# A change to a kernel

A Trainium2 kernel in Tile. Each change is traced through the code before it is run; then its result is given, and at the end why.

## The inputs

From the reference program:

~~~python
kernel_name = 'mk_pixart_seq_d2_seqx_r4_3214d6'
~~~

The reference program's inputs, by name, type and shape:

~~~text
x: float32 [32, 128, 256]
cond_1024: float32 [32, 256]
ctx_1024: float32 [32, 128, 256]
mask_BxS2_bf0: bool [32, 128]
L0_xcond_ada_w: float32 [256, 1536]
L0_xcond_ada_b: float32 [1536]
L0_xcond_qkv_w: float32 [256, 768]
L0_xcond_qkv_b: float32 [768]
L0_xcond_sa_proj_w: float32 [256, 256]
L0_xcond_sa_proj_b: float32 [256]
L0_xcond_q_w: float32 [256, 256]
L0_xcond_q_b: float32 [256]
L0_xcond_kv_w: float32 [256, 512]
L0_xcond_kv_b: float32 [512]
L0_xcond_ca_proj_w: float32 [256, 256]
L0_xcond_ca_proj_b: float32 [256]
L0_xcond_fc1_w: float32 [256, 1024]
L0_xcond_fc1_b: float32 [1024]
L0_xcond_fc2_w: float32 [1024, 256]
L0_xcond_fc2_b: float32 [256]
L1_xcond_ln1_w: float32 [512, 256]
L1_xcond_ln1_b: float32 [512]
L1_xcond_ln2_w: float32 [512, 256]
L1_xcond_ln2_b: float32 [512]
L1_xcond_ln3_w: float32 [512, 256]
L1_xcond_ln3_b: float32 [512]
L1_xcond_qkv_w: float32 [768, 256]
L1_xcond_sa_out_w: float32 [256, 256]
L1_xcond_q_w: float32 [256, 256]
L1_xcond_k_w: float32 [256, 256]
L1_xcond_v_w: float32 [256, 256]
L1_xcond_ca_out_w: float32 [256, 256]
L1_xcond_ffn_w1: float32 [1024, 256]
L1_xcond_ffn_b1: float32 [1024]
L1_xcond_ffn_w2: float32 [256, 1024]
L1_xcond_ffn_b2: float32 [256]
~~~

## The kernel

This version passes the check below. Lines that stand in the diff are not repeated here, as marked.

~~~python
from contextlib import ExitStack
import numpy as np
import concourse.bass as bass
import concourse.tile as tile
from concourse import mybir
from concourse._compat import with_exitstack
from concourse.masks import make_identity
F32 = mybir.dt.float32
U8 = mybir.dt.uint8
AF = mybir.ActivationFunctionType
ALU = mybir.AluOpType
AX = mybir.AxisListType
PSUM = bass.MemoryType.PSUM
P = 128
B, S, D, H, HD, DF = 32, 128, 256, 16, 16, 1024
KC = D // P
FC = DF // P
GB = 2
GT = GB * S
# ... lines 20 to 26 stand in the diff
class Clock:
# ... lines 28 to 34 stand in the diff
            took *= self.PACE
        end = max(ready + self.HOP, self.free[engine]) + took
        self.free[engine] = end
        return end + self.DRAIN if engine == "pe" else end
    def act(self, ready, took, table=None):
        if table and table != self.table:
            took += self.TABLE
            self.table = table
        return self.run("act", ready, took)
    def dma(self, ready, took=2.3):
        self.free["sp"] = max(ready + self.HOP, self.free["sp"]) + 0.06
# ... lines 46 to 54 stand in the diff
        self.waiting = []
    def spawn(self, gen, owner):
        self.step([gen, None, owner])
    def step(self, task):
        task[1] = next(task[0], None)
        if task[1] is not None:
            self.waiting.append(task)
    def order(self, task, start):
        rank = task[1][2]
        return (rank, task[2].group, start)
    def run(self):
        while self.waiting:
            def start(task):
                ready, kinds, _ = task[1]
                return max(ready() if callable(ready) else ready, self.clock.slot(kinds))
            now = self.clock.free["pe"] + 0.05
            task = min(self.waiting, key=lambda t: (0,) + self.order(t, start(t)) if start(t) <= now else (1, start(t)))
            assert start(task) < NEVER
            self.waiting.remove(task)
            self.step(task)
class Stream:
# ... lines 76 to 92 stand in the diff
        self.there = [0.0, NEVER]
    def used(self):
        self.left -= 1
        if self.left == 0:
            self.there[1] = self.load()
@with_exitstack
def two_blocks(ctx: ExitStack, tc: tile.TileContext, a: dict, out: bass.AP):
    nc = tc.nc
    def pool(name, bufs, **kw):
        return ctx.enter_context(tc.tile_pool(name=name, bufs=bufs, **kw))
    const = pool("const", 1)
    dram = pool("dram", 1, space=bass.MemoryType.DRAM)
    dram2 = pool("dram2", 2 * NS, space=bass.MemoryType.DRAM)
    ps_sc = pool("ps_sc", 1, space=PSUM)
# ... lines 107 to 115 stand in the diff
    def mm(shape, name):
        return ps_mm.tile(shape, F32, tag="mm", name=name)
    def load(t, name, eng=None):
        (eng or nc.sync).dma_start(out=t, in_=a[name].rearrange("(c p) n -> p c n", p=P))
        return clock.dma(clock.free["pe"], 6.0)
    def weight(rows, cols, uses, *names):
        t = const.tile([P, rows // P, cols], F32, name=f"w_{names[0]}")
        def second():
            n = cols // len(names)
            for i, name in enumerate(names):
                end = load(t[:, :, i * n:(i + 1) * n], f"L1_xcond_{name}")
            return end
        return Weight(t, uses, second)
    w_qkv = weight(D, 3 * D, 3, "qkv_w")
    w_sa = weight(D, D, 1, "sa_out_w")
    w_q = weight(D, D, 1, "q_w")
    w_kv = weight(D, 2 * D, 2, "k_w", "v_w")
    w_ca = weight(D, D, 1, "ca_out_w")
    w_fc1 = weight(D, DF, FC, "ffn_w1")
    w_fc2 = weight(DF, D, 1, "ffn_w2")
    ident = const.tile([P, P], F32, name="ident")
    make_identity(nc, ident)
    neg_half = const.tile([P, GB], F32, name="neg_half")
    nc.gpsimd.memset(neg_half, -0.5)
    rows = const.tile([P, C + 1], F32, name="rows")
    nc.sync.dma_start(out=rows, in_=a["rows"])
# ... lines 142 to 154 stand in the diff
        n = a[name].shape[0] // P
        nc.scalar.dma_start(out=flat[at:at + n, :], in_=a[name].rearrange("(c p) -> c p", p=P))
        vectors[name] = (at, at + n)
        at += n
    n_vectors = at
    cols = const.tile([P, n_vectors], F32, name="cols")
    vectors = {name: cols[:, lo:hi] for name, (lo, hi) in vectors.items()}
    c_ada = vectors["L0_xcond_ada_b"]
    c_ln = [vectors[f"L1_xcond_ln{i}_b"] for i in (1, 2, 3)]
    c_qkv = vectors["L0_xcond_qkv_b"]
    c_q = vectors["L0_xcond_q_b"]
# ... lines 166 to 177 stand in the diff
    nc.scalar.dma_start(out=ada_hi, in_=src[:, :, 4 * D:])
# ... lines 179 to 185 stand in the diff
    load(w_q.t, "L0_xcond_q_w")
    load(w_ca.t, "L0_xcond_ca_proj_w")
    def load_rows(name, src, n=P):
        t = const.tile([n, D], F32, name=f"r_{name}")
        nc.sync.dma_start(out=t, in_=src.partition_broadcast(n))
        return t
    gbias = {name: load_rows(f"gate_{name}", a["L0_xcond_ada_b"][at:at + D], B)
             for name, at in (("sa", 2 * D), ("ff", 5 * D))}
    r_sa = load_rows("sa", a["L0_xcond_sa_proj_b"])
    r_ca = load_rows("ca", a["L0_xcond_ca_proj_b"])
    r_fc2 = load_rows("fc2", a["L0_xcond_fc2_b"])
    r_f2 = load_rows("f2", a["L1_xcond_ffn_b2"])
    masks = dram.tile([B, S], F32, name="mask_dram")
    zeros = dram.tile([B, S], F32, name="zero_dram")
# ... lines 200 to 213 stand in the diff
        ps = mm([P, KC, B], f"ps_emb_{name}")
        for c in range(KC):
            nc.tensor.transpose(ps[:, c, :], src[:, c * P:(c + 1) * P], ident[:B, :B])
        embT[name] = const.tile([P, KC, B], F32, name=f"embT_{name}")
        nc.vector.tensor_copy(embT[name], ps)
    ps = mm([P, n_vectors], "ps_cols")
    nc.tensor.transpose(ps, flat[:n_vectors, :], ident[:n_vectors, :n_vectors])
    nc.vector.tensor_copy(cols, ps)
    mf = p_s.tile([B, S], F32, tag="mask", name="mf", bufs=2)
    nc.vector.tensor_scalar(mf, m8, -BIG, None, ALU.mult)
    nc.sync.dma_start(out=masks, in_=mf)
    def modulation(name, w, emb, bias, wcol, bcol, one):
        ps = mm([P, KC, B], f"ps_mod_{name}")
        t = const.tile([P, KC, B], F32, name=f"mod_{name}")
        for c in range(KC):
            at = wcol + c * P
            for k in range(KC):
                nc.tensor.matmul(
                    ps[:, c, :], lhsT=w[:, k, at:at + P], rhs=embT[emb][:, k, :],
                    start=(k == 0), stop=(k == KC - 1),
                )
        for c in range(KC):
            b = bias[:, bcol // P + c:bcol // P + c + 1]
            nc.vector.tensor_scalar(t[:, c, :], ps[:, c, :], b, 1.0 if one else 0.0, ALU.add, ALU.add)
        end = clock.run("dve", clock.run("pe", 0.0, 1.0), 0.4)
        clock.hold("mm", end)
        return t
    mods, gates = {}, {}
    mods["L0", "sa"] = (modulation("sa_scale", ada_lo, "silu", c_ada, D, D, True),
                        modulation("sa_shift", ada_lo, "silu", c_ada, 0, 0, False))
    def gated(name, w, wcol):
        ps = mm([B, D], f"ps_gate_{name}")
        for k in range(KC):
            nc.tensor.matmul(ps, lhsT=embT["silu"][:, k, :], rhs=w[:, k, wcol:wcol + D],
                             start=(k == 0), stop=(k == KC - 1))
        t = gbias[name]
        nc.vector.tensor_tensor(t, ps, t, ALU.add)
        end = clock.run("dve", clock.run("pe", 0.0, 0.9), 0.4)
        clock.hold("mm", end)
        gates[name] = dram.tile([B, D], F32, name=f"gate_dram_{name}")
# ... lines 254 to 260 stand in the diff
            nc.tensor.matmul(ps, lhsT=wide[:, k, :], rhs=w[:, k, :], start=(k == 0), stop=(k == KC - 1))
        nc.vector.tensor_tensor(row, row, ps, ALU.add)
        end = clock.run("dve", clock.run("pe", 0.0, 0.9), 0.8)
        clock.hold("mm", end)
    def the_rest():
        yield 12.0, "mm", 2
        gated("sa", ada_lo, 2 * D)
        yield 12.0, "mm", 2
        with_values("sa", r_sa, c_qkv[:, 2 * KC:3 * KC], w_sa.t)
        yield 12.0, "mm", 2
        with_values("ca", r_ca, c_kv[:, KC:2 * KC], w_ca.t)
        yield 12.0, "mm", 2
        shift = modulation("ff_shift", ada_lo, "silu", c_ada, 3 * D, 3 * D, False)
        load(w_fc1.t, "L0_xcond_fc1_w")
        yield 12.0, "mm", 2
        mods["L0", "ff"] = (modulation("ff_scale", ada_hi, "silu", c_ada, 0, 4 * D, True), shift)
        yield 12.0, "mm", 2
        gated("ff", ada_hi, D)
        for i in (1, 2, 3):
            yield 12.0, "mm", 2
            gamma = modulation(f"ln{i}_gamma", lnw[i - 1], "raw", c_ln[i - 1], 0, 0, True)
            yield 12.0, "mm", 2
            mods["L1", i] = gamma, modulation(f"ln{i}_beta", lnw[i - 1], "raw", c_ln[i - 1], D, D, False)
# ... lines 284 to 289 stand in the diff
        for b in range(GB):
            st = p_s.tile([P, 6], F32, tag="st", name=f"st_{name}_{b}")
            nc.vector.bn_stats(st, x[:, b, :])
            nc.vector.bn_aggr(mv[:, b, :], st)
        t = clock.run("dve", ready, 1.2)
        ve = p_s.tile([P, GB], F32, tag="ve", name=f"ve_{name}")
        nc.gpsimd.tensor_scalar(ve, mv[:, :, 1], eps, None, ALU.add)
        rstd = p_s.tile([P, GB], F32, tag="rstd", name=f"rstd_{name}")
        nc.gpsimd.tensor_tensor(rstd, ve, neg_half, ALU.pow)
        t = clock.run("pool", t, 1.3)
        yield t, "", 0
        xn = wm.tokens(f"xn_{name}")
        for b in range(GB):
            nc.vector.tensor_scalar(xn[:, b, :], x[:, b, :], mv[:, b, 0:1], rstd[:, b:b + 1],
                                    ALU.subtract, ALU.mult)
        t = clock.run("dve", t, 1.0)
        return (yield from transposed(wm.xt, xn, t, mod, g, name))
    def transposed(to, xn, t, mod, g, name):
        yield (lambda: t if mod is None or mod in mods else NEVER), "mm", 1
        ps = mm([P, KC, GB, S], f"ps_xt_{name}")
        for c in range(KC):
            for b in range(GB):
                nc.tensor.transpose(ps[:, c, b, :], xn[:, b, c * P:(c + 1) * P], ident)
        t = clock.run("pe", t, 0.44)
        if mod is None:
            nc.scalar.copy(to.rearrange("p c (b s) -> p c b s", s=S), ps)
            t = clock.act(t, 0.6)
        else:
            scale, shift = mods[mod]
            ends = []
            for b in range(GB):
                for c in range(KC):
                    at = g * GB + b
                    one = to[:, c, b * S:(b + 1) * S]
                    if c:
                        nc.scalar.activation(one, ps[:, c, b, :], AF.Identity,
                                             bias=shift[:, c, at:at + 1], scale=scale[:, c, at:at + 1])
                        ends.append(clock.act(t, 0.45))
                    else:
                        nc.vector.tensor_scalar(one, ps[:, c, b, :], scale[:, c, at:at + 1],
                                                shift[:, c, at:at + 1], ALU.mult, ALU.add)
                        ends.append(clock.run("dve", t, 0.41))
            t = max(ends)
        clock.hold("mm", t)
        return t
    def after(wm, w, ready):
        at = int(wm.group >= NG)
        return lambda: max(ready() if callable(ready) else ready, w.there[at])
    def rows_T(w, col, src, n, name):
        ps = mm([P, n, GT], f"ps_{name}")
        for c in range(n):
            for k in range(KC):
                at = col + c * P
                nc.tensor.matmul(ps[:, c, :], lhsT=w.t[:, k, at:at + P], rhs=src[:, k, :],
# ... lines 344 to 350 stand in the diff
            for k in range(KC):
                nc.tensor.matmul(ps[:, b, :], lhsT=src[:, k, b * S:(b + 1) * S],
# ... lines 353 to 367 stand in the diff
            t = clock.act(t, 0.47)
            for e in range(2):
# ... lines 370 to 381 stand in the diff
        nc.gpsimd.tensor_tensor(st[:, 0], st[:, 0], st[:, 1], ALU.add)
        t = clock.run("pool", t, 1.27)
        yield t, "", 0
        for e in range(2):
# ... lines 386 to 395 stand in the diff
            for c in range(C):
                for r in range(R):
                    nc.tensor.matmul(sc[:, r, c * S:(c + 1) * S], lhsT=lhs(slice(32 * r, 32 * r + 32), c),
                                     rhs=rhs(slice(32 * r, 32 * r + 32), c), start=True, stop=True)
            return sc
        def maxima(b):
            cut = slice(b * S, (b + 1) * S)
            sc = group_rows(b, lambda p, c: q[p, c, cut], lambda p, c: k[p, c, cut], "s")
            end = clock.run("pe", t, 0.9)
            for r in range(0, R, 2):
                nc.vector.tensor_reduce(top[:, r:r + 2, TOP:TOP + 2 * C:2],
                                        sc[:, r:r + 2, :].rearrange("p r (c s) -> p r c s", s=S), AX.X, ALU.max)
            if masked:
                at = top[:, :, TOP:TOP + 2 * C:2]
                nc.vector.tensor_scalar(at, at, 2.0, 0.5, ALU.mult, ALU.mult)
            t_top[b] = clock.run("dve", end, 2.4)
            clock.hold("sc", t_top[b])
        def queries(b):
            cut = slice(b * S, (b + 1) * S)
# ... lines 415 to 436 stand in the diff
            for c in range(C):
                for r in range(R):
# ... lines 439 to 453 stand in the diff
            at = clock.dma(end)
            for c in range(C):
                nc.sync.dma_start(out=wm.xt[64 * (c % 2):64 * (c % 2) + 64, c // 2, :], in_=ou[0:P:2, c, :])
                clock.dma(end)
            yield at - 0.3, "", 0
            few = p_s.tile([P, w], F32, tag="few", name=f"few_{name}")
            nc.sync.dma_start(out=few, in_=sums.rearrange("c r (t w) -> (c r t) w", w=w))
            at = clock.dma(at)
            yield at, "", 0
            nc.vector.reciprocal(few, few)
            at = clock.run("dve", at, 0.4)
            inv = dram2.tile([H, GT], F32, tag="inv", name=f"inv_{name}")
# ... lines 466 to 472 stand in the diff
                last = clock.dma(at, 2.8)
# ... lines 474 to 496 stand in the diff
                if gate is None:
                    nc.gpsimd.tensor_tensor(x[:, b, :], x[:, b, :], bias, ALU.add)
                else:
                    gb = p_s.tile([P, D], F32, tag="gb", name=f"gb_{name}_{b}", bufs=2)
                    nc.gpsimd.tensor_tensor(gb, gate[:, b, :], bias, ALU.mult)
                    nc.gpsimd.tensor_tensor(x[:, b, :], x[:, b, :], gb, ALU.add)
                    clock.run("pool", 0.0, 0.8)
                clock.run("pool", 0.0, 0.8)
        yield after(wm, w, ready), "mm", 1
        t = ready() if callable(ready) else ready
        ps = mm([P, GB, D], f"ps_{name}")
        for b in range(GB):
            for k in range(n):
                nc.tensor.matmul(ps[:, b, :], lhsT=lhs(k, b), rhs=w.t[:, k, :], start=(k == 0), stop=(k == n - 1))
        w.used()
        t = clock.run("pe", t, 0.86 * n)
        if gate is None:
            nc.vector.tensor_tensor(x, ps, x, ALU.add)
            t = clock.run("dve", t, 0.69)
            clock.hold("mm", t)
        else:
            nc.vector.tensor_tensor(gate, ps, gate, ALU.mult)
            t = clock.run("dve", t, 0.69)
            clock.hold("mm", t)
            nc.gpsimd.tensor_tensor(x, gate, x, ALU.add)
# ... lines 522 to 586 stand in the diff
            t_cxt = yield from transposed(wm.cxt, cx, t, None, g, f"cx{wm.group}")
            t = yield from normed_T(wm, x, tx, 1e-6 if first else 1e-5, ("L0", "sa") if first else ("L1", 1), g,
                                    f"{'a' if first else 'd'}{g}")
            t = yield from (first_block if first else second_block)(wm, x, t, t_cxt, g)
            if first:
                gate = yield from load_gate(wm, "ff", g)
                to, args = middle, (w_fc1, c_fc1, w_fc2, r_fc2, gate, f"c{g}")
# ... lines 594 to 620 stand in the diff
_TURNED = {"L1_xcond_qkv_w": 2, "L1_xcond_q_w": 1, "L1_xcond_k_w": 1}
def _constants():
    half = HD // 2
    row = np.arange(P)
    inv = 1.0 / np.float32(10000.0) ** (np.arange(half, dtype=np.float32) / np.float32(half))
    ang = np.arange(S, dtype=np.float32)[None, :] * inv[row % half][:, None].astype(np.float32)
    cos, sin = np.tile(np.cos(ang), GB), np.tile(np.sin(ang), GB)
    rope = np.stack([np.stack([cos, sin], 1), np.stack([-sin, cos], 1)], 1)
    at = row % (P // R)
    rows = np.stack([at == TOP + 2 * c for c in range(C)] + [at == MASK], 1)
    return {k: np.ascontiguousarray(v, np.float32) for k, v in (("rope", rope), ("rows", rows))}
def _halves_first(w):
    return w.reshape(D, H, 2, HD // 2).transpose(0, 2, 1, 3).reshape(D, D)
def kernel(**inputs):
    import concourse.bacc as bacc
    from concourse.bass_utils import run_bass_kernel_spmd
    nc = bacc.Bacc("TRN2", target_bir_lowering=False, num_devices=1)
    arrays, args = {}, {}
    for name, v in {**inputs, **_constants()}.items():
        v = np.asarray(v)
        if name in _TRANSPOSED:
            v = v.T
        if name in _TURNED:
            n = _TURNED[name]
            v = np.concatenate([_halves_first(v[:, i * D:(i + 1) * D]) for i in range(n)] + [v[:, n * D:]], 1)
        v = np.ascontiguousarray(v)
        arrays[f"in_{name}"] = v
        args[name] = nc.dram_tensor(f"in_{name}", v.shape, mybir.dt.from_np(v.dtype), kind="ExternalInput").ap()
    out = nc.dram_tensor("out", (B, S, D), F32, kind="ExternalOutput").ap()
    with tile.TileContext(nc) as tc, tc.manual_schedule():
        two_blocks(tc, args, out)
    r = run_bass_kernel_spmd(nc, [arrays], core_ids=[0])
    return r.results[0]["out"]
~~~

## The check

Each version is built for the chip and then run in the instruction-level simulator with its race detector on. The run must end, and the outputs must be finite and agree with the reference within bounds. A version can fail by a data race, a semaphore race, a deadlock, NaN or inf, wrong values, a read of memory that it has not written, or a refusal by the build. The simulator fills memory that was never written with NaN and refuses most reads of bytes that still belong to an earlier tile. Tile gives a tile its slot at its first write; tiles of one tag take their slots in the order in which the code first writes them, while other ready work may be reordered; a deadlock over slots is found when the kernel is built.

## Change 1, to the kernel above

~~~diff
--- before.py
+++ after.py
@@ -20,7 +20,8 @@
 NG = B // GB
 SCALE = HD ** -0.5
 BIG = 3.0e38
-NS = 4
+NS = 6
+NA = 3
 R, C = 4, 4
 TOP, MASK = 1, 9
 NEVER = 1e9
@@ -28,7 +29,8 @@
     HOP, TABLE, PACE, DRAIN = 0.12, 1.3, 1.1, 0.35
     def __init__(self):
         self.free = dict.fromkeys(("pe", "dve", "act", "pool", "sp"), 0.0)
-        self.slots = {"sc": [0.0], "at": [0.0, 0.0], "mm": [0.0, 0.0], "pt": [0.0, 0.0]}
+        many = {"sc": 1, "at": 2, "mm": 2, "pt": 2, "set": NA, "ou": NA, "st": 2, "ht": 2, "x": NS + 1}
+        self.slots = {kind: [0.0] * n for kind, n in many.items()}
         self.table = None
     def run(self, engine, ready, took):
         if engine == "pe":
@@ -46,9 +48,15 @@
         return self.free["sp"] + took
     def slot(self, kinds):
         return max([min(self.slots[k]) for k in kinds.split()], default=0.0)
-    def hold(self, kind, until, since=None):
+    def take(self, kind):
         at = self.slots[kind]
-        at[at.index(min(at) if since is None else since)] = until
+        i = at.index(min(at))
+        at[i] = NEVER
+        return i
+    def give(self, kind, i, at):
+        self.slots[kind][i] = at
+    def hold(self, kind, until):
+        self.give(kind, self.take(kind), until)
 class Tasks:
     def __init__(self, clock):
         self.clock = clock
@@ -76,17 +84,17 @@
     def __init__(self, pool, const, i):
         self.group = i
         self.y = pool(f"y{i}", 1)
-        self.h = pool(f"h{i}", 3)
+        self.xt = const.tile([P, KC, GT], F32, name=f"xt{i}")
+        self.cxt = const.tile([P, KC, GT], F32, name=f"cxt{i}")
+    def tokens(self, name):
+        return self.y.tile([P, GB, D], F32, tag="y", name=name)
+class Heads:
+    def __init__(self, const, i):
         self.q = const.tile([P, C, GT], F32, name=f"queries{i}")
         self.k = const.tile([P, C, GT], F32, name=f"keys{i}")
         self.v = const.tile([P, GB, D, 2], F32, name=f"values{i}")
-        self.xt = const.tile([P, KC, GT], F32, name=f"xt{i}")
-        self.cxt = const.tile([P, KC, GT], F32, name=f"cxt{i}")
         self.top = const.tile([P, R, P // R], F32, name=f"top{i}")
-    def tokens(self, name):
-        return self.y.tile([P, GB, D], F32, tag="y", name=name)
-    def part(self, shape, name):
-        return self.h.tile(shape, F32, tag="h", name=name)
+        self.qa = const.tile([P, C, S], F32, name=f"qa{i}")
 class Weight:
     def __init__(self, t, uses, load):
         self.t, self.left, self.load = t, uses * NG, load
@@ -107,9 +115,13 @@
     ps_at = pool("ps_at", 2, space=PSUM)
     ps_mm = pool("ps_mm", 2, space=PSUM)
     streams = [Stream(pool, const, i) for i in range(NS)]
-    xs = pool("xs", NS + 1)
-    p_p = pool("p_p", 4)
-    p_a = pool("p_a", NS)
+    heads = [Heads(const, i) for i in range(NA)]
+    xs = [const.tile([P, GB, D], F32, name=f"x{i}") for i in range(NS + 1)]
+    exps = [[const.tile([P, 2, C * S], F32, name=f"exp{i}_{r}") for r in range(0, R, 2)] for i in range(2)]
+    ous = [const.tile([P, C, GT], F32, name=f"ou{i}") for i in range(NA)]
+    sts = [const.tile([P, 4, GT], F32, name=f"st{i}") for i in range(2)]
+    hts = [[const.tile([P, FC // 2, GT], F32, name=f"ht{i}_{f}") for f in range(2)] for i in range(2)]
+    p_a = pool("p_a", 1)
     p_s = pool("p_s", 4)
     clock = Clock()
     tasks = Tasks(clock)
@@ -142,13 +154,14 @@
     rope = const.tile([P, 2, 2, GT], F32, name="rope")
     ada_lo, late = w_fc1.t, w_fc2.t.rearrange("p (k n) d -> p k (n d)", k=KC)
     ada_hi, lnw = late[:, :, 0:2 * D], [late[:, :, 2 * D:]]
-    lnw += [streams[NS - 1].part([P, KC, 2 * D], f"lnw{i}") for i in (2, 3)]
-    cond = p_a.tile([B, D], F32, tag="qa", name="cond")
+    lnw += [t.rearrange("p (k f) n -> p k (f n)", k=KC) for t in hts[1]]
+    clock.slots["ht"][1] = NEVER
+    cond = p_a.tile([B, D], F32, name="cond")
     nc.sync.dma_start(out=cond, in_=a["cond_1024"])
     src = a["L0_xcond_ada_w"].rearrange("(c p) n -> p c n", p=P)
     nc.scalar.dma_start(out=ada_lo[:, :, 0:2 * D], in_=src[:, :, 0:2 * D])
     vectors = {}
-    flat = p_a.tile([64, P], F32, tag="qa", name="flat")
+    flat = p_a.tile([64, P], F32, name="flat")
     at = 0
     for name in ("L0_xcond_ada_b", "L1_xcond_ln1_b", "L1_xcond_ln2_b", "L1_xcond_ln3_b", "L0_xcond_qkv_b",
                  "L0_xcond_q_b", "L0_xcond_kv_b", "L0_xcond_fc1_b", "L1_xcond_ffn_b1"):
@@ -166,12 +179,11 @@
     c_kv = vectors["L0_xcond_kv_b"]
     c_fc1 = vectors["L0_xcond_fc1_b"]
     c_f1 = vectors["L1_xcond_ffn_b1"]
-    def load_pair(pool, tag, src, g):
-        t = pool.tile([P, GB, D], F32, tag=tag, name=f"{tag}_in_{g}")
+    def load_pair(t, src, g):
         nc.sync.dma_start(out=t, in_=src[g * GB:(g + 1) * GB].rearrange("b s d -> s b d"))
         return t, clock.dma(clock.free["pe"], 4.0)
     def load_group(wm, g):
-        return load_pair(xs, "x", a["x"], g), load_pair(wm.y, "y", a["ctx_1024"], g)
+        return load_pair(xs[g], a["x"], g), load_pair(wm.tokens(f"y_in_{g}"), a["ctx_1024"], g)
     loads = [load_group(streams[0], 0)]
     load(w_qkv.t, "L0_xcond_qkv_w")
     nc.scalar.dma_start(out=ada_lo[:, :, 2 * D:], in_=src[:, :, 2 * D:4 * D])
@@ -179,7 +191,7 @@
     for i in (1, 2, 3):
         load(lnw[i - 1], f"L1_xcond_ln{i}_w", nc.scalar)
     loads += [load_group(streams[i], i) for i in range(1, NS)]
-    m8 = p_a.tile([B, S], U8, tag="qa", name="m8")
+    m8 = p_a.tile([B, S], U8, name="m8")
     nc.sync.dma_start(out=m8, in_=a["mask_BxS2_bf0"])
     load(w_kv.t, "L0_xcond_kv_w")
     load(w_sa.t, "L0_xcond_sa_proj_w")
@@ -200,14 +212,14 @@
     zf = p_s.tile([B, S], F32, tag="mask", name="zf", bufs=2)
     nc.gpsimd.memset(zf, 0.0)
     nc.sync.dma_start(out=zeros, in_=zf)
-    for i, wm in enumerate(streams):
+    for i, hd in enumerate(heads):
         eng = nc.vector if i == 0 else nc.gpsimd
-        eng.memset(wm.top, 0.0)
+        eng.memset(hd.top, 0.0)
         for c in range(C):
-            eng.tensor_copy(wm.q[:, c, :], rows[:, C:C + 1].to_broadcast([P, GT]))
-            eng.tensor_copy(wm.k[:, c, :], rows[:, c:c + 1].to_broadcast([P, GT]))
-        eng.memset(wm.v, 1.0)
-    silu = p_a.tile([B, D], F32, tag="qa", name="silu")
+            eng.tensor_copy(hd.q[:, c, :], rows[:, C:C + 1].to_broadcast([P, GT]))
+            eng.tensor_copy(hd.k[:, c, :], rows[:, c:c + 1].to_broadcast([P, GT]))
+        eng.memset(hd.v, 1.0)
+    silu = p_a.tile([B, D], F32, name="silu")
     nc.scalar.activation(silu, cond, AF.Silu)
     embT = {}
     for name, src in (("silu", silu), ("raw", cond)):
@@ -254,7 +266,7 @@
         nc.sync.dma_start(out=gates[name], in_=t)
         clock.dma(end)
     def with_values(name, row, bias, w):
-        wide = p_a.tile([P, KC, P], F32, tag="qa", name=f"wide_{name}")
+        wide = p_a.tile([P, KC, P], F32, tag="wide", name=f"wide_{name}")
         ps = mm([P, D], f"ps_bias_{name}")
         for k in range(KC):
             nc.vector.tensor_copy(wide[:, k, :], bias[:, k:k + 1].to_broadcast([P, P]))
@@ -284,6 +296,7 @@
             if i == 1:
                 load(w_fc2.t, "L0_xcond_fc2_w")
         nc.sync.dma_start(out=rope, in_=a["rope"])
+        clock.give("ht", 1, clock.free["pe"])
     def normed_T(wm, x, ready, eps, mod, g, name):
         mv = p_s.tile([P, GB, 2], F32, tag="mv", name=f"mv_{name}")
         yield ready, "", 0
@@ -344,7 +357,7 @@
                                  start=(k == 0), stop=(k == KC - 1))
         w.used()
         return ps
-    def values(wm, w, col, src, t, name):
+    def values(wm, hd, w, col, src, t, name):
         yield after(wm, w, t), "mm", 3
         ps = mm([P, GB, D], f"ps_v_{name}")
         for b in range(GB):
@@ -353,15 +366,16 @@
                                  rhs=w.t[:, k, col:col + D], start=(k == 0), stop=(k == KC - 1))
         w.used()
         end = clock.run("pe", t, 1.72)
-        nc.scalar.copy(wm.v[:, :, :, 0], ps)
+        nc.scalar.copy(hd.v[:, :, :, 0], ps)
         end = clock.act(end, 0.6)
         clock.hold("mm", end)
         return end
     def plain(to, wm, w, col, src, t, bias, name):
-        yield after(wm, w, t), "mm", 3
+        yield after(wm, w, t), "mm st", 3
         ps = rows_T(w, col, src, KC, name)
         t = clock.run("pe", t, 1.72)
-        st = wm.part([P, KC, GT], f"st_{name}")
+        slot = clock.take("st")
+        st = sts[slot]
         for c in range(KC):
             at = col // P + c
             nc.scalar.activation(st[:, c, :], ps[:, c, :], AF.Identity, bias=bias[:, at:at + 1])
@@ -370,12 +384,14 @@
                 nc.sync.dma_start(out=to[0:P:2, 2 * c + e, :], in_=st[64 * e:64 * e + 64, c, :])
                 there = clock.dma(t)
         clock.hold("mm", t)
+        clock.give("st", slot, there)
         return there
     def turned(to, wm, w, col, src, t, name):
-        yield after(wm, w, t), "mm", 3
+        yield after(wm, w, t), "mm st", 3
         ps = rows_T(w, col, src, KC, name)
         t = clock.run("pe", t, 1.72)
-        st = wm.part([P, 2, 2, GT], f"st_{name}")
+        slot = clock.take("st")
+        st = sts[slot].rearrange("p (a e) s -> p a e s", a=2)
         nc.vector.tensor_tensor(st, ps.unsqueeze(2).to_broadcast([P, 2, 2, GT]), rope, ALU.mult)
         t = clock.run("dve", t, 1.25)
         clock.hold("mm", t)
@@ -386,10 +402,11 @@
             for c in range(C):
                 nc.sync.dma_start(out=to[2 * e:P:4, c, :], in_=st[32 * c:32 * c + 32, 0, e, :])
                 there = clock.dma(t)
+        clock.give("st", slot, there)
         return there
-    def attention(wm, masked, t, name, done):
-        q, k, v, top = wm.q, wm.k, wm.v, wm.top
-        qa, pt = {}, {}
+    def attention(wm, hd, masked, t, name, done):
+        q, k, v, top, qa = hd.q, hd.k, hd.v, hd.top, hd.qa
+        pt = {}
         t_top, t_qa, t_pt = {}, {}, {}
         def group_rows(b, lhs, rhs, what):
             sc = ps_sc.tile([P, R, C * S], F32, tag="sc", name=f"{what}_{name}_{b}")
@@ -415,22 +432,18 @@
             ps = ps_at.tile([P, S], F32, tag="at", name=f"topT_{name}_{b}")
             nc.tensor.transpose(ps, top.rearrange("p r i -> p (r i)"), ident)
             end = clock.run("pe", t_top[b], 0.11)
-            qa[b] = p_a.tile([P, C, S], F32, tag="qa", name=f"qa_{name}_{b}")
-            nc.vector.tensor_tensor(qa[b], q[:, :, cut], ps.unsqueeze(1).to_broadcast([P, C, S]), ALU.subtract)
+            nc.vector.tensor_tensor(qa, q[:, :, cut], ps.unsqueeze(1).to_broadcast([P, C, S]), ALU.subtract)
             t_qa[b] = clock.run("dve", end, 0.69)
             clock.hold("at", t_qa[b])
         def exponentials(b):
             cut = slice(b * S, (b + 1) * S)
-            sc = group_rows(b, lambda p, c: k[p, c, cut], lambda p, c: qa[b][p, c, :], "t")
+            sc = group_rows(b, lambda p, c: k[p, c, cut], lambda p, c: qa[p, c, :], "t")
             end = clock.run("pe", t_qa[b], 0.9)
-            pt[b] = []
+            pt[b] = clock.take("pt")
             for r in range(0, R, 2):
-                e = p_p.tile([P, 2, C * S], F32, tag="pt", name=f"pt_{name}_{b}_{r}")
-                nc.scalar.activation(e, sc[:, r:r + 2, :], AF.Exp, scale=SCALE)
-                pt[b].append(e)
+                nc.scalar.activation(exps[pt[b]][r // 2], sc[:, r:r + 2, :], AF.Exp, scale=SCALE)
             t_pt[b] = clock.act(end, 1.98, "exp")
             clock.hold("sc", t_pt[b])
-            clock.hold("pt", NEVER + t_pt[b])
         def products(b, ou):
             cut = slice(b * S, (b + 1) * S)
             av = ps_at.tile([P, C * S], F32, tag="at", name=f"av_{name}_{b}")
@@ -439,15 +452,16 @@
                     at = (R * c + r) * HD
                     lhs = v[:, b, at:at + HD, :].rearrange("p d t -> p (d t)")
                     nc.tensor.matmul(av[32 * r:32 * r + 32, c * S:(c + 1) * S], lhsT=lhs,
-                                     rhs=pt[b][r // 2][:, r % 2, c * S:(c + 1) * S], start=True, stop=True)
+                                     rhs=exps[pt[b]][r // 2][:, r % 2, c * S:(c + 1) * S], start=True, stop=True)
             end = clock.run("pe", t_pt[b], 0.9)
-            clock.hold("pt", end, NEVER + t_pt[b])
+            clock.give("pt", pt[b], end)
             nc.scalar.copy(ou[:, :, cut], av.rearrange("p (c s) -> p c s", s=S))
             end = clock.act(end, 0.6)
             clock.hold("at", end)
             return end
-        def over_sums(ou, end):
+        def over_sums(slot, end):
             w = H * GT // P
+            ou = ous[slot]
             yield end, "", 0
             sums = dram2.tile([C, R, GT], F32, tag="sums", name=f"sums_{name}")
             nc.sync.dma_start(out=sums.rearrange("c r s -> r c s"), in_=ou[1:P:32, :, :])
@@ -466,7 +480,7 @@
             nc.sync.dma_start(out=inv.rearrange("h (t w) -> (h t) w", w=w), in_=few)
             at = clock.dma(at)
             yield at - 0.3, "", 0
-            by = wm.part([P, KC, GT], f"by_{name}")
+            by = ou[:, 0:KC, :]
             for c in range(KC):
                 nc.sync.dma_start(out=by[:, c, :],
                                   in_=inv[8 * c:8 * c + 8, :].unsqueeze(1).to_broadcast([8, HD, GT]))
@@ -474,23 +488,25 @@
             yield last, "", 0
             nc.vector.tensor_tensor(wm.xt, wm.xt, by, ALU.mult)
             done.append(clock.run("dve", last, 0.65))
-        ou = None
+            clock.give("ou", slot, done[0])
+        slot = None
         for b in range(GB + 2):
             if b < GB:
                 yield t, "sc", 0
                 maxima(b)
             if b >= 2:
-                yield t_pt[b - 2], "at", 1
-                if ou is None:
-                    ou = wm.part([P, C, GT], f"ou_{name}")
-                end = products(b - 2, ou)
+                yield t_pt[b - 2], "at" if slot is not None else "at ou", 1
+                if slot is None:
+                    slot = clock.take("ou")
+                end = products(b - 2, ous[slot])
             if 1 <= b <= GB:
                 yield t_qa[b - 1], "sc pt", 0
                 exponentials(b - 1)
             if b < GB:
                 yield t_top[b], "at", 0
                 queries(b)
-        tasks.spawn(over_sums(ou, end), wm)
+        tasks.spawn(over_sums(slot, end), wm)
+        return end
     def project(wm, x, lhs, n, w, ready, bias, gate, name):
         if bias is not None:
             for b in range(GB):
@@ -522,65 +538,79 @@
             t = clock.run("pool", t, 1.27)
         return t
     def fed_forward(wm, x, t, w1, b1, w2, b2, gate, name):
-        ht = []
+        slot = None
         for f in range(FC):
-            yield after(wm, w1, t), "mm", 3
-            if f % (FC // 2) == 0:
-                ht.append(wm.part([P, FC // 2, GT], f"ht_{name}_{f}"))
+            yield after(wm, w1, t), "mm ht" if slot is None else "mm", 3
+            if slot is None:
+                slot = clock.take("ht")
+                ht = hts[slot]
             ps = rows_T(w1, f * P, wm.xt, 1, f"h_{name}_{f}")
             end = clock.run("pe", t, 0.86)
-            nc.scalar.activation(ht[-1][:, f % (FC // 2), :], ps[:, 0, :], AF.Gelu, bias=b1[:, f:f + 1])
+            nc.scalar.activation(ht[f // (FC // 2)][:, f % (FC // 2), :], ps[:, 0, :], AF.Gelu, bias=b1[:, f:f + 1])
             end = clock.act(end, 0.42, "gelu")
             clock.hold("mm", end)
         def lhs(k, b):
             return ht[k // (FC // 2)][:, k % (FC // 2), b * S:(b + 1) * S]
-        return (yield from project(wm, x, lhs, FC, w2, end, b2, gate, name))
+        t = yield from project(wm, x, lhs, FC, w2, end, b2, gate, name)
+        clock.give("ht", slot, clock.free["pe"])
+        return t
     def load_gate(wm, which, g):
         yield lambda: 0.0 if which in gates else NEVER, "", 0
         t = wm.tokens(f"gate_{which}_{g}")
         nc.sync.dma_start(out=t, in_=gates[which][g * GB:(g + 1) * GB, :].partition_broadcast(P))
         clock.dma(0.0)
         return t
-    def mask_row(wm, src, g):
+    def mask_row(hd, src, g):
         row = src.rearrange("b s -> (b s)")[g * GT:(g + 1) * GT].unsqueeze(0).unsqueeze(0)
-        nc.sync.dma_start(out=wm.k[MASK:P:32, :, :], in_=row.to_broadcast([R, C, GT]))
-        clock.dma(0.0)
-    def attended(wm, x, masked, ts, w, bias, gate, eps, mod, g, name, then):
+        nc.sync.dma_start(out=hd.k[MASK:P:32, :, :], in_=row.to_broadcast([R, C, GT]))
+        return clock.dma(0.0)
+    def attended(wm, at, x, masked, ts, w, bias, gate, eps, mod, g, name, then):
         done = []
-        yield from attention(wm, masked, ts, name, done)
+        end = yield from attention(wm, heads[at], masked, ts, name, done)
         if masked:
-            mask_row(wm, zeros, 0)
+            end = mask_row(heads[at], zeros, 0)
+        clock.give("set", at, end)
         t = yield from project(wm, x, lambda k, b: wm.xt[:, k, b * S:(b + 1) * S], KC, w,
                                lambda: done[0] if done else NEVER, bias, gate, name)
         return (yield from normed_T(wm, x, t, eps, mod, g, then))
     middle = dram.tile([B, S, D], F32, name="middle")
     todo = list(range(NS, 2 * NG))
-    spare = [1]
+    def take_heads():
+        yield 0.0, "set", 0
+        return clock.take("set")
     def first_block(wm, x, t, t_cxt, g):
         n = f"a{g}"
-        yield from plain(wm.q, wm, w_qkv, 0, wm.xt, t, c_qkv, f"q_{n}")
+        at = yield from take_heads()
+        hd = heads[at]
+        yield from plain(hd.q, wm, w_qkv, 0, wm.xt, t, c_qkv, f"q_{n}")
         gate = yield from load_gate(wm, "sa", g)
-        tk = yield from plain(wm.k, wm, w_qkv, D, wm.xt, t, c_qkv, f"k_{n}")
-        yield from values(wm, w_qkv, 2 * D, wm.xt, t, n)
-        t = yield from attended(wm, x, False, tk, w_sa, r_sa, gate, 1e-6, None, g, n, f"b{g}")
+        tk = yield from plain(hd.k, wm, w_qkv, D, wm.xt, t, c_qkv, f"k_{n}")
+        yield from values(wm, hd, w_qkv, 2 * D, wm.xt, t, n)
+        t = yield from attended(wm, at, x, False, tk, w_sa, r_sa, gate, 1e-6, None, g, n, f"b{g}")
         n = f"b{g}"
-        yield from plain(wm.k, wm, w_kv, 0, wm.cxt, t_cxt, c_kv, f"k_{n}")
-        mask_row(wm, masks, g)
-        tq = yield from plain(wm.q, wm, w_q, 0, wm.xt, t, c_q, f"q_{n}")
-        yield from values(wm, w_kv, D, wm.cxt, t_cxt, n)
-        return (yield from attended(wm, x, True, tq, w_ca, r_ca, None, 1e-6, ("L0", "ff"), g, n, f"c{g}"))
+        at = yield from take_heads()
+        hd = heads[at]
+        yield from plain(hd.k, wm, w_kv, 0, wm.cxt, t_cxt, c_kv, f"k_{n}")
+        mask_row(hd, masks, g)
+        tq = yield from plain(hd.q, wm, w_q, 0, wm.xt, t, c_q, f"q_{n}")
+        yield from values(wm, hd, w_kv, D, wm.cxt, t_cxt, n)
+        return (yield from attended(wm, at, x, True, tq, w_ca, r_ca, None, 1e-6, ("L0", "ff"), g, n, f"c{g}"))
     def second_block(wm, x, t, t_cxt, g):
         n = f"d{g}"
-        yield from turned(wm.q, wm, w_qkv, 0, wm.xt, t, f"q_{n}")
-        tk = yield from turned(wm.k, wm, w_qkv, D, wm.xt, t, f"k_{n}")
-        yield from values(wm, w_qkv, 2 * D, wm.xt, t, n)
-        t = yield from attended(wm, x, False, tk, w_sa, None, None, 1e-5, ("L1", 2), g, n, f"e{g}")
+        at = yield from take_heads()
+        hd = heads[at]
+        yield from turned(hd.q, wm, w_qkv, 0, wm.xt, t, f"q_{n}")
+        tk = yield from turned(hd.k, wm, w_qkv, D, wm.xt, t, f"k_{n}")
+        yield from values(wm, hd, w_qkv, 2 * D, wm.xt, t, n)
+        t = yield from attended(wm, at, x, False, tk, w_sa, None, None, 1e-5, ("L1", 2), g, n, f"e{g}")
         n = f"e{g}"
-        yield from turned(wm.k, wm, w_kv, 0, wm.cxt, t_cxt, f"k_{n}")
-        tq = yield from turned(wm.q, wm, w_q, 0, wm.xt, t, f"q_{n}")
-        yield from values(wm, w_kv, D, wm.cxt, t_cxt, n)
-        return (yield from attended(wm, x, False, tq, w_ca, None, None, 1e-5, ("L1", 3), g, n, f"f{g}"))
-    def stream(wm, loaded):
+        at = yield from take_heads()
+        hd = heads[at]
+        yield from turned(hd.k, wm, w_kv, 0, wm.cxt, t_cxt, f"k_{n}")
+        tq = yield from turned(hd.q, wm, w_q, 0, wm.xt, t, f"q_{n}")
+        yield from values(wm, hd, w_kv, D, wm.cxt, t_cxt, n)
+        return (yield from attended(wm, at, x, False, tq, w_ca, None, None, 1e-5, ("L1", 3), g, n, f"f{g}"))
+    def stream(wm, mine, loaded):
         while loaded:
             first, g = wm.group < NG, wm.group % NG
             (x, tx), (cx, t) = loaded
@@ -594,27 +624,27 @@
             else:
                 to, args = out, (w_fc1, c_f1, w_fc2, r_f2, None, f"f{g}")
             then = todo.pop(0) if todo else None
-            loaded = []
-            def load_x():
-                loaded.append(load_pair(xs, "x", a["x"] if then < NG else middle, then % NG))
-            early = then is not None and spare[0] > 0
-            if early:
-                spare[0] -= 1
-                load_x()
+            loaded, other = [], None
+            def load_x(i):
+                loaded.append(load_pair(xs[i], a["x"] if then < NG else middle, then % NG))
+            if then is not None and clock.slot("x") < NEVER:
+                other = clock.take("x")
+                load_x(other)
             t = yield from fed_forward(wm, x, t, *args)
             yield t, "", 0
             nc.sync.dma_start(out=to[g * GB:(g + 1) * GB].rearrange("b s d -> s b d"), in_=x)
-            clock.dma(t)
+            end = clock.dma(t)
             if then is not None:
-                if early:
-                    spare[0] += 1
+                if other is None:
+                    load_x(mine)
                 else:
-                    load_x()
-                loaded.append(load_pair(wm.y, "y", a["ctx_1024"], then % NG))
+                    clock.give("x", mine, end)
+                    mine = other
+                loaded.append(load_pair(wm.tokens(f"y_in_{then}"), a["ctx_1024"], then % NG))
                 wm.group = then
     tasks.spawn(the_rest(), streams[0])
     for i in range(NS):
-        tasks.spawn(stream(streams[i], loads[i]), streams[i])
+        tasks.spawn(stream(streams[i], clock.take("x"), loads[i]), streams[i])
     tasks.run()
 _TRANSPOSED = [f"L1_xcond_{n}" for n in (
     "ln1_w", "ln2_w", "ln3_w", "qkv_w", "sa_out_w", "q_w", "k_w", "v_w", "ca_out_w", "ffn_w1", "ffn_w2")]
~~~

### Trace

1. The diff, in order.
 - `NS` goes from 4 to 6, with `NA = 3`. `Clock` gains slots `set`, `ou`, `st`, `ht`, `x`, plus `take` and `give`.
 - `Stream` loses pool `h`, and q/k/v/top move to three `Heads`, each with one `qa`.
 - Pools `xs`, `p_p` and most of `p_a` become const lists `xs`, `exps`, `ous`, `sts`, `hts`. `p_s = pool("p_s", 4)` stays.
 - `lnw` 2 and 3 alias `hts[1]`, with clock slot 1 held until `the_rest` ends.
 - `plain`, `turned`, `attention`, `over_sums` and `fed_forward` take list slots. `by` aliases `ou`.
 - The blocks take a set through `take_heads`, and `stream` swaps x buffers by index.

2. Space, in bytes per partition. Weights are 32768. ident, rope, row biases, embT, mods, cols and small tiles are about 14100. Six streams at 6144 give 36864, and three heads at 14848 give 44544. xs is 14336, exps 16384, ous 12288, sts 8192, hts 16384, p_a 3712, p_s about 4200. The total is near 203800, against about 212992 usable by the Trainium skill's SBUF page. It fits by roughly 9 KB.

3. Shapes. `hts[1]` tiles are `[P, 4, 256]`, and `"p (k f) n -> p k (f n)"` with k=2 gives `[P, 2, 512]`, which is 2*D. `sts` as `(a e)` gives `[P, 2, 2, 256]`, matching `rope`. `by = ou[:, 0:KC, :]` is `[P, 2, 256]`, matching `wm.xt`. All agree.

4. Is `ou` overwritten by `by` too early? The reads of `ou[1:P:32]` and `ou[0:P:2]` are issued earlier in the code on the same const tile, so Tile orders the write behind them. `give("ou", ...)` follows the multiply. Closed.

5. Is one `qa` enough? Trip b=0 writes it in `queries(0)`. Trip b=1 reads it in `exponentials(0)`, then rewrites it in `queries(1)`. Trip b=2 reads it in `exponentials(1)`. No read follows the wrong write.

6. Does a shared set leave a stale mask? `plain` and `turned` fill even partitions; `MASK:P:32` is 9, 41, 73, 105. The masked attention ends with `end = mask_row(heads[at], zeros, 0)` before `clock.give("set", at, end)`, so the next owner finds zeros.

7. Do `set`, `pt` and `ou` close a cycle among the generators? At most three streams hold a set. If two hold `pt` and wait for `ou`, at most one other active stream holds `ou`; the remaining `ou` slots belong to `over_sums`, which needs only DMA and VectorE. Progress continues. A second-block stream can hold a set while waiting for reloaded weights, but among ready tasks of equal rank `order` favours the lower group, so group 15 comes before 16 there. `ht` is taken only once `w1` is ready. No cycle shows.

8. The x buffers: `clock.take("x")` at the six spawns gives 0 to 5, matching `load_pair(xs[g], ...)`. Slot 6 is the spare, and a finished buffer is given back after its store is issued. Consistent.

9. `p_s` keeps four buffers while there are six streams. `normed_T` writes `mv`, `ve` and `rstd`, then does `yield t, "", 0`, and only afterwards reads `mv[:, b, 0:1]` and `rstd`. Four streams could never hold more than four. Can six streams hold five? The clock decides, by the rule `start(t) <= now` with `now = pe + 0.05`, else the earliest start.

10. First trips. Loads are stamped about 4.18 for x0, 4.24 for its context, and about 4.5 to 5.1 for streams 1 to 5 (some intermediate loads are not printed). `the_rest` waits for 12.0.
 - Each context transpose costs PE 0.44*1.1 = 0.484 and ACT 0.6, and holds `mm` until ACT ends. Those ends are about 5.91, 6.51, 7.11, 7.71.
 - Each first half of `normed_T` costs DVE 1.2, then Pool 1.3. Stream 0 resumes at 4.18+0.12+1.2+0.12+1.3 = 6.92. Pool then paces the next ones: stream 1 at 8.22, stream 2 at 9.52.

11. The selections.
 - Stream 0 transposes and normalises (one `mv` live), then stream 1 (two). Stream 2 starts at slot 5.91; PE reaches only 5.81, since `clock.run("pe", t, 0.44)` uses t and not the slot time. It normalises (three live).
 - Stream 3 starts at 6.51, before stream 0's 6.92. PE is 6.30, now 6.35, so stream 3's rank 0 step with x ready near 4.8 runs (four live: 0, 1, 2, 3).
 - Stream 0 at 6.92 beats stream 4 at 7.11, reads its `mv`, and three remain. Stream 4 starts at 7.11; PE 6.78, now 6.83; it normalises (four live: 1, 2, 3, 4).
 - Stream 5 starts at 7.71, still before stream 1's 8.22. PE 7.27, now 7.32, so stream 5's normalisation is chosen while stream 1 is not yet eligible. Five are live: 1, 2, 3, 4, 5.

12. Does the unprinted part of the clock undo this? The deciding gap is 8.22 against 7.71: two Pool turns after stream 0 against four ACT copies. A uniform shift of the loads moves both. A slower DVE only delays stream 1 further. The gap looks stable.

13. What follows in the instruction stream? `nc.vector.bn_aggr(mv[:, b, :], st)` of stream 5 needs a fifth `mv` slot. The slot to be freed first is stream 1's, whose last reader is `nc.vector.tensor_scalar(xn[:, b, :], ...)`, written later in the code for the same engine. The kernel runs under `tc.manual_schedule()`, and the generators fix the order. VectorE is strict FIFO by the Trainium skill's PSUM page, so if that order is kept, `bn_aggr` stands in front of the instruction that frees its slot. `rstd` and `ve` have the same count of four. If the builder may move stream 1's ready `tensor_scalar` ahead, the cycle opens; the printed lines do not settle that.

14. Of the other `p_s` tags, `few` is live only with an `ou`, so at most three; `gb` and `st` are used inside one step; `mask` has two tiles, `zf` and `mf`, and `bufs=2`; `inv` and `sums` are in pool `dram2`, not in `p_s`. None exceeds its count.

15. Weighing: data flow, shapes, space and shared sets hold. The one fault found is the fifth live `mv` tile in four slots on the first round, leading to a slot wait that its own engine must satisfy later. The forecast is a deadlock over slots found while building, with doubt about how strictly the written order is kept.

Verdict before the run: it deadlocks (chance of passing: 33 in 100).

### Result

The version deadlocked.

~~~text
DeadlockException: Deadlock detected!
Tile mv_a5_381 (needed by I-384, InstBNStatsAggregate from kernel.py::306) is waiting for a slot of tag 'mv' of pool 'p_s' (bufs=4); all of that tag's slots are held by mv_a1_310, mv_a2_327, mv_a3_344, mv_a4_364.
If the tiles on a line above must be live at the same time, raise bufs= for their tag or give some of them another tag.
  line 680, in kernel: with tile.TileContext(nc) as tc, tc.manual_schedule():
~~~

## Trying a fix

Steps 11 and 13 found this: `mv_a5_381`, needed by I-384, is stream 5's fifth tile; `mv_a1_310` to `mv_a4_364` fill `bufs=4`. `NS = 6` set it off. `mv` and `rstd`, both read after the yield, get a slot per stream; `ve` and `st` do not.

~~~diff
--- before.py
+++ after.py
@@ -299,5 +299,5 @@
         clock.give("ht", 1, clock.free["pe"])
     def normed_T(wm, x, ready, eps, mod, g, name):
-        mv = p_s.tile([P, GB, 2], F32, tag="mv", name=f"mv_{name}")
+        mv = p_s.tile([P, GB, 2], F32, tag="mv", name=f"mv_{name}", bufs=NS)
         yield ready, "", 0
         for b in range(GB):
@@ -308,5 +308,5 @@
         ve = p_s.tile([P, GB], F32, tag="ve", name=f"ve_{name}")
         nc.gpsimd.tensor_scalar(ve, mv[:, :, 1], eps, None, ALU.add)
-        rstd = p_s.tile([P, GB], F32, tag="rstd", name=f"rstd_{name}")
+        rstd = p_s.tile([P, GB], F32, tag="rstd", name=f"rstd_{name}", bufs=NS)
         nc.gpsimd.tensor_tensor(rstd, ve, neg_half, ALU.pow)
         t = clock.run("pool", t, 1.3)
~~~

Each of the six streams runs at most one `normed_T` at a time, so six slots cover every `mv` and `rstd` alive across the yield. The clock does not model these tags, so the written order stays the same. The two added slots per tag hold 16 and 8 bytes of data per partition, small against the roughly 9 KB estimated free. The remaining risk is a space total or a later fault that the early deadlock hid. Chance of passing: 85 in 100.

The patched version passed the check.

The pass confirms that the patch cures the fault: six `mv` slots cover six streams, and no overlap or part of the change is given up; the patched version was not run on a chip. "stream 5's fifth tile" is false: `mv_a5_381` is the fifth live tile, and stream 5 holds one. The `rstd` hunk was not tested alone, and its write is on Pool, its reader on VectorE, so the pass does not show that `rstd` needs a slot per stream. The 16 and 8 bytes are per slot.

## Why change 1 failed

Rule, from the code and the message: an SBUF or PSUM tag whose tiles are read after a `yield` needs as many buffers as tiles live at once across paused generators, when the freeing read is written behind the next tile's first write on the same engine and `tc.manual_schedule()` keeps that order, as here, or depends on work that must wait for that write. With four streams the same lines were safe, since each holds at most one `mv`. That the build keeps this order is shown by the message.

On a chip. The build stops while the instructions are being ordered, so no program exists and nothing reaches a chip.

The trace in hindsight. The forecast was right, by the right cause. Steps 9, 11 and 13 decided it.

Step 1 is false in what replaces what: in the diff `ous`, `sts` and `hts` take the place of tiles of pool `h`, and the working `qa` tiles of `p_a` become the `qa` of each `Heads`. This has no part in the fault.

Step 12 is false in "two Pool turns after stream 0": 8.22 is 6.92 + 1.3, one turn. Step 11's "PE 7.27, now 7.32" should be 7.26 and 7.31 (4.844 + 5 × 0.484 = 7.264). Neither alters the choice.

The result settles step 13's doubt: the later `tensor_scalar` was not moved ahead to free a slot. Step 10 is false in "some intermediate loads are not printed", and step 12 in "the unprinted part of the clock": those lines stand in the diff, and they give load stamps of 4.54 to 5.08 for streams 1 to 5, as step 10 has them. The patched version passed, so no second fault was hidden.

To carry over. When a change raises the number of interleaved generators, compare each shared tag's `bufs` with the tiles those generators can leave live across a yield, and check whether the freeing read is written after the next tile's first write on the same engine under `tc.manual_schedule()`, or depends on work that must wait for that write.
